# A change to a kernel

A Trainium2 kernel in Tile. Each change is traced through the code before it is run; then its result is given, and at the end why.

## The inputs

From the reference program:

~~~python
kernel_name = 'mk_metaformer_d2_conv_nchw128_67af74'
~~~

The reference program's inputs, by name, type and shape:

~~~text
x: float32 [4, 128, 128, 128]
L0_conv_w_off: float32 [18, 128, 3, 3]
L0_conv_w_conv: float32 [128, 128, 3, 3]
L0_ffn_router_w: float32 [128, 8]
L0_ffn_router_b: float32 [8]
L0_ffn_expert_w: float32 [8, 128, 128]
L0_ffn_expert_b: float32 [8, 128]
L1_conv_alphas: float32 [128, 128]
L1_conv_betas: float32 [128, 128]
L1_ffn_gate_w: float32 [64, 128]
L1_ffn_gate_b: float32 [64]
L1_ffn_weight1: float32 [64, 129, 512]
L1_ffn_weight2: float32 [64, 513, 128]
~~~

## The kernel

This version passes the check below. Parts that the changes do not touch are left out, as marked.

~~~python
from contextlib import ExitStack
import concourse.bass as bass
import concourse.tile as tile
from concourse import mybir
from concourse.masks import make_identity
from concourse._compat import with_exitstack
F32 = mybir.dt.float32
I32 = mybir.dt.int32
U32 = mybir.dt.uint32
AF = mybir.ActivationFunctionType
ALU = mybir.AluOpType
AX = mybir.AxisListType
PSUM = bass.MemoryType.PSUM
DRAM = bass.MemoryType.DRAM
P = 128
NB = 4
NTOK = P * P
E0 = 8
E1 = 64
HID = 512
NJ = HID // P
TOPK = 8
TAPS = 9
EPS_C = 1e-6
EPS_T = 1e-5
RB = 8
# ... lines 27 to 37 stand in the diff
    def __getattr__(self, name):
        issue = getattr(self.engine, name)
        def issued(*args, **kwargs):
            return self.tc.keep_in_program_order(issue(*args, **kwargs))
        return issued
class Engines:
    def __init__(self, tc):
        nc = tc.nc
# ... lines 46 to 51 stand in the diff
        y, z = 1 + 2 * g, 126 - 2 * g
        groups.append(([y, y + 1, z, z + 1], [3, 2, 1, 0], [(0, y, 2), (2, z, 2)]))
    groups.append(([63, 64, 65, 0], [2, 1, 0, 3], [(0, 63, 3), (3, 0, 1)]))
    return groups
@with_exitstack
def metaformer_kernel(
    ctx: ExitStack,
    tc: tile.TileContext,
    x: bass.AP,
    w_off: bass.AP,
    w_conv: bass.AP,
    router_w: bass.AP,
    router_b: bass.AP,
    expert_w: bass.AP,
    expert_b: bass.AP,
    alphas: bass.AP,
    gate_w: bass.AP,
    gate_b: bass.AP,
    weight1: bass.AP,
    weight2: bass.AP,
    out: bass.AP,
):
    nc = tc.nc
    out_cm = out.rearrange("b c h w -> b c (h w)")
    const = ctx.enter_context(tc.tile_pool(name="const", bufs=1))
    dram = ctx.enter_context(tc.tile_pool(name="dram", bufs=1, space=DRAM))
    ident = const.tile([P, P], F32, name="ident")
    make_identity(nc, ident)
    eps_c = const.tile([P, 1], F32, name="eps_c")
    nc.vector.memset(eps_c, EPS_C)
    eps_t = const.tile([P, 1], F32, name="eps_t")
    nc.vector.memset(eps_t, EPS_T)
    x2_d = dram.tile([NB * NTOK, P], F32, name="x2_d")
    log_d = [dram.tile([2 * E1, NTOK], F32, name=f"log_d{p}") for p in range(NB // 2)]
    def rstd_of(pool, mv, n, eps, tag):
        r = pool.tile([P, n], F32, name=f"{tag}_rs", tag=f"{tag}_rs")
        nc.scalar.activation(r, mv[:, :, 1], AF.Sqrt, bias=eps)
        nc.vector.reciprocal(r, r)
        return r
    def layernorm(pool, src, dst, n, eps, tag):
        st = pool.tile([P, n, 6], F32, name=f"{tag}_st", tag=f"{tag}_st")
        mv = pool.tile([P, n, 2], F32, name=f"{tag}_mv", tag=f"{tag}_mv")
        for i in range(n):
            nc.vector.bn_stats(st[:, i, :], src(i))
            nc.vector.bn_aggr(mv[:, i, :], st[:, i, :])
        r = rstd_of(pool, mv, n, eps, tag)
        nb = pool.tile([P, n], F32, name=f"{tag}_nb", tag=f"{tag}_nb")
        nc.vector.scalar_tensor_tensor(nb, mv[:, :, 0], -1.0, r, ALU.mult, ALU.mult)
        for i in range(n):
            nc.scalar.activation(
                dst(i), src(i), AF.Identity, bias=nb[:, i : i + 1], scale=r[:, i : i + 1]
            )
    with ExitStack() as main:
        wts = main.enter_context(tc.tile_pool(name="wts", bufs=1))
# ... lines 106 to 120 stand in the diff
                self.table = tabs.tile([TW * TC, 2 * P], F32, name=f"table{b}", tag="table")
# ... lines 122 to 131 stand in the diff
                    out=self.xc[t], in_=x[self.b, :, t * RB : (t + 1) * RB, :]
                )
            def border(self):
                eng.sync.dma_start(
                    out=self.grid[0:P, 0 : TC : TC - 1, :],
                    in_=zeros.rearrange("p (j e) -> p j e", j=2),
                )
                eng.sync.dma_start(
                    out=self.grid[P:TW, 0 : TC : TC - 1, :],
                    in_=zeros[0:1].rearrange("p (j e) -> p j e", j=2),
                )
        first = Image(0)
        first.load(0)
        first.load(1)
        woff_sb = wts.tile([P, TAPS, 32], F32, name="woff_sb")
        nc.vector.memset(woff_sb, 0.0)
        nc.sync.dma_start(out=woff_sb[:, :, 0 : 2 * TAPS], in_=w_off)
        wconv_sb = wts.tile([P, TAPS, P], F32, name="wconv_sb")
        nc.sync.dma_start(out=wconv_sb, in_=w_conv)
        rw_sb = wts.tile([P, E0], F32, name="rw_sb")
        nc.sync.dma_start(out=rw_sb, in_=router_w)
        rb_bc = wts.tile([P, E0], F32, name="rb_bc")
        nc.sync.dma_start(out=rb_bc, in_=router_b.unsqueeze(0).to_broadcast([P, E0]))
        ew_sb = wts.tile([P, E0, P], F32, name="ew_sb")
        nc.sync.dma_start(out=ew_sb, in_=expert_w.rearrange("e d c -> d e c"))
        eb_sb = wts.tile([4 * E0, 4, P], F32, name="eb_sb")
        nc.vector.memset(eb_sb, 0.0)
        for s in range(4):
            nc.sync.dma_start(out=eb_sb[s * E0 : (s + 1) * E0, s, :], in_=expert_b)
# ... lines 161 to 167 left out
        nc.sync.dma_start(out=gb_sb, in_=gate_b.unsqueeze(1))
        flip = wts.tile([P, P], F32, name="flip")
        nc.gpsimd.memset(flip, 0.0)
        for base in (0, -P):
            nc.gpsimd.affine_select(
                out=flip,
                in_=flip,
                compare_op=ALU.not_equal,
                fill=1.0,
                base=base,
                pattern=[[1, P]],
                channel_multiplier=1,
            )
        by_i = wts.tile([P, CB, 3, 3], I32, name="by_i")
        nc.gpsimd.iota(by_i, pattern=[[1, CB], [1, 3], [0, 3]], base=0, channel_multiplier=0)
        by = wts.tile([P, CB, TAPS], F32, name="by")
        nc.vector.tensor_copy(by, by_i.rearrange("p y a b -> p y (a b)"))
        bx_i = wts.tile([P, 3, 3], I32, name="bx_i")
        nc.gpsimd.iota(bx_i, pattern=[[0, 3], [1, 3]], base=0, channel_multiplier=1)
        bx = wts.tile([P, TAPS], F32, name="bx")
        nc.vector.tensor_copy(bx, bx_i.rearrange("p a b -> p (a b)"))
        e_i = wts.tile([P, E0], I32, name="e_i")
        nc.gpsimd.iota(e_i, pattern=[[1, E0]], base=0, channel_multiplier=0)
        e_f = wts.tile([P, E0], F32, name="e_f")
        nc.vector.tensor_copy(e_f, e_i)
        def stats_tile(pool, n, tag):
            return pool.tile([P, n, 2], F32, name=f"{tag}_mv", tag=f"{tag}_mv")
        def stats(pool, src, mv, tag):
            st = pool.tile([P, 6], F32, name=f"{tag}_st", tag=f"{tag}_st")
            eng.vector.bn_stats(st, src)
            eng.vector.bn_aggr(mv, st)
# ... lines 199 to 205 stand in the diff
            return r, nb
        def normalise(src, dst, n, rn):
            r, nb = rn
            for i in range(n):
                eng.scalar.activation(
                    dst(i), src(i), AF.Identity, bias=nb[:, i : i + 1], scale=r[:, i : i + 1]
                )
        def transposes(src, n, by=None):
            tr = bank([P, n, P], "tr")
            for i in range(n):
                if by is None:
                    eng.tensor.transpose(tr[:, i, :], src(i), ident)
                else:
                    eng.tensor.matmul(
# ... lines 220 to 226 stand in the diff
            if t == 0:
                eng.vector.memset(xp[:, 0:2, :], 0.0)
                eng.vector.memset(ent[:, 0, :], 0.0)
            if last:
                eng.vector.memset(xp[:, 2:3, :], 0.0)
                eng.vector.memset(ent[:, 1, :], 0.0)
            else:
                eng.vector.memset(xp[:, 2:, 0 : P + 2 : P + 1], 0.0)
                if t == 0 and 0 not in im.xc:
                    im.load(0)
# ... lines 237 to 274 stand in the diff
            )
# ... lines 276 to 304 stand in the diff
            for a, z in ((y0, cut), (cut, y1)):
                if z > a:
                    c = a // CB
                    if c not in im.off:
                        im.off[c] = pa.tile(
                            [P, CB, 2 * TAPS], F32, name=f"off{im.b}_{c}", tag="off"
                        )
                    i = a - (i0 - 1)
                    eng.vector.tensor_copy(
# ... lines 314 to 321 stand in the diff
            up = pt.tile([P, CB, TAPS], F32, name=f"up{which}", tag="up")
            w = pt.tile([P, 2, CB, TAPS], F32, name=f"w{which}", tag=f"w{which}")
# ... lines 324 to 337 stand in the diff
            off = im.off.pop(q).rearrange("p y (k d) -> p y k d", d=2)
            py = pt.tile([P, CB, TAPS], F32, name="py", tag="py")
            eng.vector.scalar_tensor_tensor(
                py, by, float(q * CB), off[:, :, :, 0], ALU.add, ALU.add
            )
            px = pt.tile([P, CB, TAPS], F32, name="px", tag="px")
# ... lines 344 to 350 stand in the diff
            eng.vector.tensor_copy(im.index[:, rows, :], xlo)
            im.weight[q] = pw.tile(
                [P, CB, TAPS, 4], F32, name=f"weight{im.b}_{q}", tag="weight", bufs=3 * P // CB // 2
# ... lines 354 to 378 stand in the diff
                self.rows, self.minus, self.runs = rows, minus, runs
            def begin(self):
# ... lines 381 to 437 stand in the diff
                            stop=(v == 3),
# ... lines 439 to 480 stand in the diff
            i8 = pb.tile([P, 4, E0], U32, name="i8", tag="i8")
            for s in range(4):
                eng.vector.max(out=m8[:, s, :], in_=lg[:, s, :])
# ... lines 484 to 498 stand in the diff
                oh.rearrange("p s j e -> p (s j) e"),
                e_f.unsqueeze(1).to_broadcast([P, 8, E0]),
# ... lines 501 to 506 stand in the diff
                share.rearrange("p s j -> p (s j)").unsqueeze(2).to_broadcast([P, 8, E0]),
                ALU.mult,
# ... lines 509 to 541 stand in the diff
                        pe[:, e, :],
                        gate[:, s, 4 * h + e : 4 * h + e + 1],
                        x1[:, s, :],
# ... lines 545 to 598 stand in the diff
                    out=log_d[b // 2][h : h + E1, y * P : (y + n) * P],
                    in_=lq[:, s : s + n, :].rearrange("p s c -> p (s c)"),
# ... lines 601 to 670 stand in the diff
    inv_sum = []
    poolT = keep.tile([P, E1, NB], F32, name="poolT")
    with ExitStack() as top:
        big = top.enter_context(tc.tile_pool(name="big", bufs=1))
        sm = top.enter_context(tc.tile_pool(name="sm", bufs=1))
        p_k = top.enter_context(tc.tile_pool(name="p_k", bufs=2, space=PSUM))
        for p in range(NB // 2):
            lo = keep.tile([P, NTOK], F32, name=f"chosen{p}")
            for h in range(4):
                c = slice(h * NTOK // 4, (h + 1) * NTOK // 4)
                nc.sync.dma_start(out=lo[:, c], in_=log_d[p][:, c])
            m8 = sm.tile([P, TOPK], F32, name="km8", tag="km8")
            nc.vector.max(out=m8, in_=lo)
            i8 = sm.tile([P, TOPK], U32, name="ki8", tag="ki8")
            nc.vector.max_index(out=i8, in_max=m8, in_values=lo)
            rest = big.tile([P, NTOK], F32, name="rest", tag="rest")
            nc.vector.match_replace(
                out=rest, in_to_replace=m8, in_values=lo, imm_value=LOWEST
            )
            nc.vector.tensor_tensor(rest, rest, lo, ALU.not_equal)
            nmax = sm.tile([P, 1], F32, name="nmax", tag="nmax")
            nc.vector.tensor_scalar(nmax, m8[:, 0:1], -1.0, None, ALU.mult)
            tot = sm.tile([P, 1], F32, name="tot", tag="tot")
            nc.scalar.activation(lo, lo, AF.Exp, bias=nmax, accum_out=tot)
            nc.vector.tensor_tensor(lo, lo, rest, ALU.mult)
            inv = keep.tile([P, 1], F32, name=f"inv{p}")
            nc.vector.reciprocal(inv, tot)
            chosen.append(lo)
            inv_sum.append(inv)
            val = sm.tile([P, TOPK], F32, name="val", tag="val")
            nc.scalar.activation(val, m8, AF.Exp, bias=nmax)
            nc.vector.tensor_scalar(val, val, inv, None, ALU.mult)
            base = sm.tile([P, 1], F32, name="base", tag="base")
            for h in range(2):
                nc.vector.memset(base[h * E1 : (h + 1) * E1], float((2 * p + h) * NTOK))
            fi = sm.tile([P, TOPK], F32, name="fi", tag="fi")
            nc.vector.tensor_copy(fi, i8)
            nc.vector.tensor_scalar(fi, fi, base, None, ALU.add)
# ... lines 709 to 711 left out
            for k in range(TOPK):
                nc.gpsimd.indirect_dma_start(
                    out=tok[:, k, :],
                    out_offset=None,
                    in_=x2_d,
                    in_offset=bass.IndirectOffsetOnAxis(ap=gi[:, k : k + 1], axis=0),
                )
            layernorm(sm, lambda i: tok[:, i, :], lambda i: tok[:, i, :], TOPK, eps_t, "k")
            nc.vector.tensor_tensor(
                tok, tok, val.unsqueeze(2).to_broadcast([P, TOPK, P]), ALU.mult
            )
            pooled = sm.tile([P, P], F32, name="pooled", tag="pooled")
            nc.vector.tensor_reduce(pooled, tok.rearrange("p k c -> p c k"), AX.X, ALU.add)
            pk = p_k.tile([P, 2, E1], F32, name="pk", tag="pk")
            nc.tensor.transpose(pk.rearrange("p b e -> p (b e)"), pooled, ident)
            nc.scalar.copy(
                poolT[:, :, 2 * p : 2 * p + 2], pk.rearrange("p b e -> p e b")
            )
    outT = keep.tile([P, NB, E1], F32, name="outT")
    with ExitStack() as ffn:
        wp = ffn.enter_context(tc.tile_pool(name="wp", bufs=2))
        fp = ffn.enter_context(tc.tile_pool(name="fp", bufs=1))
        p_h = ffn.enter_context(tc.tile_pool(name="p_h", bufs=2, space=PSUM))
        p_o = ffn.enter_context(tc.tile_pool(name="p_o", bufs=1, space=PSUM))
        p_b = ffn.enter_context(tc.tile_pool(name="p_b", bufs=2, space=PSUM))
# ... lines 737 to 741 left out
        for j in range(NJ):
            pbt = p_b.tile([P, E1], F32, name="pbt", tag="pbt")
            nc.tensor.transpose(pbt, b1[:, j * P : (j + 1) * P], ident[:E1, :E1])
# ... lines 745 to 747 left out
        nc.tensor.transpose(pbt, b2, ident[:E1, :E1])
        nc.vector.tensor_copy(b2T, pbt)
        EC = 4
        po = p_o.tile([P, E1, NB], F32, name="po2", tag="po2")
        for c in range(E1 // EC):
            ce = slice(c * EC, (c + 1) * EC)
# ... lines 754 to 761 left out
            ph = p_h.tile([P, EC, NJ, NB], F32, name="ph", tag="ph")
# ... lines 763 to 771 left out
            hb = wp.tile([P, EC * NJ, NB], F32, name="hb", tag="hb")
            nc.vector.tensor_tensor(
# ... lines 774 to 777 left out
                .unsqueeze(2)
                .to_broadcast([P, EC * NJ, NB]),
                ALU.add,
            )
            nc.scalar.activation(hb, hb, AF.Gelu)
            for e in range(EC):
                for j in range(NJ):
                    nc.tensor.matmul(
                        po[:, c * EC + e, :],
# ... lines 787 to 791 left out
        nc.vector.tensor_tensor(
            outT.rearrange("p b e -> p e b"),
            po,
            b2T.unsqueeze(2).to_broadcast([P, E1, NB]),
            ALU.add,
        )
    with ExitStack() as fin:
        fi = fin.enter_context(tc.tile_pool(name="fin", bufs=3))
        fo = fin.enter_context(tc.tile_pool(name="fo", bufs=1))
        p_f = fin.enter_context(tc.tile_pool(name="p_f", bufs=4, space=PSUM))
        for p in range(NB // 2):
            px = p_f.tile([P, P], F32, name="px2", tag="pf")
            nc.tensor.transpose(
                px, outT[:, 2 * p : 2 * p + 2, :].rearrange("p b e -> p (b e)"), ident
            )
            for h in range(2):
# ... lines 808 to 810 left out
                part = slice(h * E1, (h + 1) * E1)
                nc.vector.tensor_scalar(
                    mine[part], px[part], inv_sum[p][part], None, ALU.mult
                )
                for t in range(P // RB):
                    xt = fi.tile([P, RB, P], F32, name="xt", tag="xt")
                    r0 = b * NTOK + t * RB * P
                    nc.sync.dma_start(
                        out=xt,
                        in_=x2_d[r0 : r0 + RB * P, :].rearrange("(y x) c -> x y c", x=P),
                    )
                    ob = fi.tile([P, RB, P], F32, name="ob", tag="ob")
                    for g in range(RB // 4):
                        c0 = (t * RB + 4 * g) * P
# ... lines 825 to 832 left out
                        for i in range(4):
                            nc.tensor.matmul(
                                pf[:, i, :],
                                lhsT=xt[:, 4 * g + i, :],
                                rhs=ident,
# ... lines 838 to 842 left out
                        else:
                            nc.scalar.copy(ob[:, 4 * g : 4 * g + 4, :], pf)
                    nc.scalar.dma_start(
                        out=out_cm[b, :, t * RB * P : (t + 1) * RB * P],
                        in_=ob.rearrange("p y x -> p (y x)"),
                    )
def kernel(**inputs):
    import numpy as np
    import concourse.bacc as bacc
    from concourse.bass_utils import run_bass_kernel_spmd
    w_off = inputs["L0_conv_w_off"].transpose(1, 2, 3, 0).reshape(P, TAPS, 2 * TAPS)
    w_conv = inputs["L0_conv_w_conv"].transpose(1, 2, 3, 0).reshape(P, TAPS, P)
# ... lines 855 to 870 left out
    for name, a in given.items():
        a = np.ascontiguousarray(a)
        arrays[f"in_{name}"] = a
        args.append(
            nc.dram_tensor(
                f"in_{name}", a.shape, mybir.dt.from_np(a.dtype), kind="ExternalInput"
            ).ap()
        )
    args.append(nc.dram_tensor("out_0", (NB, P, P, P), F32, kind="ExternalOutput").ap())
# ... lines 880 to 883 left out
~~~

## The check

Each version is built for the chip and then run in the instruction-level simulator with its race detector on. The run must end, and the outputs must be finite and agree with the reference within bounds. A version can fail by a data race, a semaphore race, a deadlock, NaN or inf, wrong values, a read of memory that it has not written, or a refusal by the build. The simulator fills memory that was never written with NaN and refuses most reads of bytes that still belong to an earlier tile. Tile gives a tile its slot at its first write; tiles of one tag take their slots in the order in which the code first writes them, while other ready work may be reordered; a deadlock over slots is found when the kernel is built.

## Change 1, to the kernel above

~~~diff
--- before.py
+++ after.py
@@ -27,11 +27,12 @@
 CB = 16
 TW = P + 1
 TC = P + 2
-SPARE = 12
+AHEAD = 9
+FILLS = 3
+BLOCK = 56
 LOWEST = -3.0e38
-HALFWAY = "halfway"
+FILL = "fill"
 DONE = "done"
-PIECES = 229
 class InOrder:
     def __init__(self, tc, engine):
         self.tc, self.engine = tc, engine
@@ -46,6 +47,32 @@
         self.tensor, self.vector = InOrder(tc, nc.tensor), InOrder(tc, nc.vector)
         self.scalar, self.gpsimd = InOrder(tc, nc.scalar), InOrder(tc, nc.gpsimd)
         self.sync = InOrder(tc, nc.sync)
+class Turns:
+    def __init__(self):
+        self.slot = 0
+        self.hop = 1
+        self.jobs = []
+    def start(self, job):
+        self.jobs.append([job, self.slot, False])
+    def resume(self, one):
+        what = next(one[0], DONE)
+        if what is DONE:
+            self.jobs.remove(one)
+            return False
+        one[2] = what is FILL
+        one[1] = self.slot + (0 if one[2] else what)
+        return True
+    def steps(self):
+        for one in self.jobs[:]:
+            while one[1] <= self.slot and not one[2]:
+                if not self.resume(one):
+                    break
+    def fills(self, room):
+        for one in self.jobs[:]:
+            while one[2] and room > 0:
+                room -= 1
+                if not self.resume(one):
+                    break
 def row_groups():
     groups = []
     for g in range(31):
@@ -106,15 +133,17 @@
         pa = main.enter_context(tc.tile_pool(name="pa", bufs=2))
         pt = main.enter_context(tc.tile_pool(name="pt", bufs=1))
         pw = main.enter_context(tc.tile_pool(name="pw", bufs=2))
-        pg = main.enter_context(tc.tile_pool(name="pg", bufs=3))
+        pg = main.enter_context(tc.tile_pool(name="pg", bufs=AHEAD))
         pb = main.enter_context(tc.tile_pool(name="pb", bufs=2))
-        p_x = main.enter_context(tc.tile_pool(name="p_x", bufs=4, space=PSUM))
-        p_t = main.enter_context(tc.tile_pool(name="p_t", bufs=3, space=PSUM))
-        p_cv = main.enter_context(tc.tile_pool(name="p_cv", bufs=1, space=PSUM))
+        p_x = main.enter_context(tc.tile_pool(name="p_x", bufs=2 * FILLS, space=PSUM))
+        p_s = main.enter_context(tc.tile_pool(name="p_s", bufs=1, space=PSUM))
         tabs = main.enter_context(tc.tile_pool(name="tabs", bufs=2, space=DRAM))
         def bank(shape, name):
             return p_x.tile(shape, F32, name=name, tag="bank")
         eng = Engines(tc)
+        turns = Turns()
+        sums = p_s.tile([P, 4, P], F32, name="sums")
+        small = p_s.tile([P, 4 * P], F32, name="small")
         class Image:
             def __init__(self, b):
                 self.b = b
@@ -122,10 +151,11 @@
                 self.grid = self.table.rearrange("(i j) e -> i j e", j=TC)
                 self.index = pw.tile([P, P, TAPS], I32, name=f"index{b}", tag="index")
                 self.weight = {}
-                self.xp = None
-                self.ent = None
                 self.off = {}
                 self.xc = {}
+                self.tails = {}
+                self.normed = 0
+                self.done = 0
             def load(self, t):
                 self.xc[t] = pa.tile([P, RB, P], F32, name="xc", tag="xc")
                 eng.sync.dma_start(
@@ -199,7 +229,7 @@
         def scales(pool, mv, n, eps, tag):
             r = pool.tile([P, n], F32, name=f"{tag}_rs", tag=f"{tag}_rs")
             eng.scalar.activation(r, mv[:, :, 1], AF.Sqrt, bias=eps)
-            yield
+            yield 1
             eng.vector.reciprocal(r, r)
             nb = pool.tile([P, n], F32, name=f"{tag}_nb", tag=f"{tag}_nb")
             eng.vector.scalar_tensor_tensor(nb, mv[:, :, 0], -1.0, r, ALU.mult, ALU.mult)
@@ -220,7 +250,9 @@
                         tr[:, i, :], lhsT=src(i), rhs=by, is_transpose=True, start=True, stop=True
                     )
             return tr
-        def block(im, t, together):
+        def block(im, t):
+            while im.done < t - 1:
+                yield 1
             last = t == P // RB
             xp = pa.tile([P, RB + 2, P + 2], F32, name=f"xp{im.b}_{t}", tag="xp")
             ent = pa.tile([P, RB + 1, P], F32, name=f"ent{im.b}_{t}", tag="ent")
@@ -237,38 +269,47 @@
                 xc = im.xc.pop(t)
                 if (t + 1) * RB < P and t + 1 not in im.xc:
                     im.load(t + 1)
+            im.tails[t] = (ent[:, RB, :], xp[:, RB : RB + 2, :])
+            halves = []
             def half(h):
+                yield FILL
                 tr = transposes(lambda i: xc[:, 4 * h + i, :], 4)
-                yield
+                yield turns.hop
+                raw = pa.tile([P, 4, P], F32, name="raw", tag="raw")
+                eng.scalar.copy(raw, tr)
+                yield 1
                 mv = stats_tile(pa, 4, "a")
                 for i in range(4):
-                    stats(pa, tr[:, i, :], mv[:, i, :], "a")
+                    stats(pa, raw[:, i, :], mv[:, i, :], "a")
+                    if i == 1 and turns.hop > 1:
+                        yield 1
+                yield 1
                 rn = yield from scales(pa, mv, 4, eps_c, "a")
-                yield
-                normalise(lambda i: tr[:, i, :], lambda i: ent[:, 1 + 4 * h + i, :], 4, rn)
-                yield
+                yield 1
+                normalise(lambda i: raw[:, i, :], lambda i: ent[:, 1 + 4 * h + i, :], 4, rn)
+                yield 1
+                yield FILL
                 tr = transposes(lambda i: ent[:, 1 + 4 * h + i, :], 4)
-                yield
+                yield turns.hop
                 eng.scalar.copy(xp[:, 2 + 4 * h : 6 + 4 * h, 1 : P + 1], tr)
+                halves.append(h)
             if not last:
-                yield
-                if together:
-                    pair = [half(0), half(1)]
-                    while pair:
-                        pair = [one for one in pair if next(one, DONE) is not DONE]
-                        if pair:
-                            yield
-                else:
-                    yield from half(0)
-                    yield from half(1)
+                yield 1
+                turns.start(half(0))
+                yield turns.hop
+                turns.start(half(1))
+                while len(halves) < 2:
+                    yield 1
+            while im.normed < t:
+                yield 1
             if t > 0:
-                eng.scalar.copy(ent[:, 0, :], im.ent)
-                eng.scalar.copy(xp[:, 0:2, :], im.xp[:, RB : RB + 2, :])
-            im.xp = xp
+                before = im.tails.pop(t - 1)
+                eng.scalar.copy(ent[:, 0, :], before[0])
+                eng.scalar.copy(xp[:, 0:2, :], before[1])
+            im.normed = t + 1
             n = 1 if last else RB
             i0 = t * RB
-            im.ent = ent[:, RB, :]
-            yield
+            yield 1
             pairs = ent[:, 0:2, :].rearrange("p i c -> p (i c)").unsqueeze(1)
             pairs = bass.AP(
                 pairs.tensor, pairs.offset, [pairs.ap[0], [P, n], [1, 2 * P]]
@@ -276,29 +317,34 @@
             eng.sync.dma_start(
                 out=im.grid[i0 : i0 + n, 1 : P + 1, :].rearrange("i x e -> x i e"), in_=pairs
             )
-            yield HALFWAY
+            while im.done < t:
+                yield 1
             m = 1 if last else 2
-            po = bank([P, 2, P], "po")
-            for k in range(TAPS):
-                for j in range(1 if last else 4):
-                    y = j + k // 3
-                    eng.tensor.matmul(
-                        po[32 * j : 32 * j + 32, 0:m, :],
-                        lhsT=woff_sb[:, k, :],
-                        rhs=xp[:, y : y + 4 * m - 3 : 4, k % 3 : k % 3 + P],
-                        start=(k == 0),
-                        stop=(k == TAPS - 1),
-                    )
-                if k % 3 == 2:
-                    yield
             q = 32 if last else P
             os = pa.tile([P, 2, P], F32, name="os", tag="os")
-            eng.scalar.copy(os[0:q, 0:m, :], po[0:q, 0:m, :])
-            yield
+            for i in range(m):
+                po = small[:, 2 * P : 3 * P]
+                for k in range(TAPS):
+                    for j in range(1 if last else 4):
+                        y = j + k // 3 + 4 * i
+                        eng.tensor.matmul(
+                            po[32 * j : 32 * j + 32, :],
+                            lhsT=woff_sb[:, k, :],
+                            rhs=xp[:, y, k % 3 : k % 3 + P],
+                            start=(k == 0),
+                            stop=(k == TAPS - 1),
+                        )
+                    if k % 3 == 2 and k + 1 < TAPS and turns.hop > 1:
+                        yield 1
+                yield turns.hop
+                eng.scalar.copy(os[0:q, i, :], po[0:q, :])
+            im.done = t + 1
+            yield 1
+            yield FILL
             tr = bank([P, 2, P], "tr")
             for i in range(m):
                 eng.tensor.transpose(tr[:, i, 0:q], os[0:q, i, :], ident[0:q, 0:q])
-            yield
+            yield turns.hop
             o = tr.rearrange("p i (j o) -> p (i j) o", o=32)
             y0, y1 = max(i0 - 1, 0), i0 - 1 + n
             cut = min(y1, (y0 // CB + 1) * CB)
@@ -314,8 +360,9 @@
                         im.off[c][:, a % CB : a % CB + z - a, :], o[:, i : i + z - a, 0 : 2 * TAPS]
                     )
             if y1 % CB == 0 or (y0 // CB) != (y1 - 1) // CB:
-                yield
+                yield 1
                 yield from positions(im, y0 // CB)
+            im.left -= 1
         def axis_of(pos, which):
             lo = pt.tile([P, CB, TAPS], F32, name=f"lo{which}", tag=f"lo{which}")
             li = pt.tile([P, CB, TAPS], I32, name=f"li{which}", tag="li")
@@ -324,14 +371,14 @@
             eng.vector.tensor_scalar(pos, pos, 0.0, float(TW), ALU.max, ALU.min)
             eng.vector.tensor_copy(li, pos)
             eng.vector.tensor_copy(lo, li)
-            yield
+            yield 1
             eng.vector.tensor_tensor(up, lo, pos, ALU.is_gt)
             eng.vector.tensor_tensor(lo, lo, up, ALU.subtract)
             eng.vector.tensor_scalar(lo, lo, float(TW - 1), None, ALU.min)
-            yield
+            yield 1
             eng.vector.tensor_tensor(w[:, 1], pos, lo, ALU.subtract)
             eng.vector.tensor_scalar(w[:, 0], w[:, 1], -1.0, 1.0, ALU.mult, ALU.add)
-            yield
+            yield 1
             return lo, w
         def positions(im, q):
             rows = slice(q * CB, (q + 1) * CB)
@@ -344,7 +391,7 @@
             eng.vector.tensor_tensor(
                 px, off[:, :, :, 1], bx.unsqueeze(1).to_broadcast([P, CB, TAPS]), ALU.add
             )
-            yield
+            yield 1
             ylo, wy = yield from axis_of(py, "y")
             xlo, wx = yield from axis_of(px, "x")
             eng.vector.scalar_tensor_tensor(xlo, ylo, float(TC), xlo, ALU.mult, ALU.add)
@@ -354,25 +401,17 @@
             )
             for s in range(4):
                 if s % 2 == 0:
-                    yield
+                    yield 1
                 eng.vector.tensor_tensor(
                     im.weight[q][:, :, :, s], wy[:, s % 2], wx[:, s // 2], ALU.mult
                 )
-        def table_of(im, together):
-            under_way = []
+        def table_of(im, pitch):
+            base = turns.slot
+            im.left = P // RB + 1
             for t in range(P // RB + 1):
-                under_way.append(block(im, t, together))
-                halfway = False
-                while not halfway:
-                    for one in list(under_way):
-                        try:
-                            halfway = next(one) == HALFWAY or halfway
-                        except StopIteration:
-                            under_way.remove(one)
-                    yield
-            for one in under_way:
-                for _ in one:
-                    yield
+                while turns.slot < base + int(t * pitch):
+                    yield 1
+                turns.start(block(im, t))
         class Group:
             def __init__(self, im, rows, minus, runs):
                 self.im, self.b = im, im.b
@@ -381,57 +420,63 @@
                 self.xg = pb.tile([P, 4, P], F32, name="xg", tag="xg")
                 for s, y, n in self.runs:
                     eng.sync.dma_start(out=self.xg[:, s : s + n, :], in_=x[self.b, :, y : y + n, :])
-            def sums(self):
-                self.pc = p_cv.tile([P, 4, P], F32, name="pc", tag="pc")
-                self.x1 = pb.tile([P, 4, P], F32, name="x1", tag="x1", bufs=6)
-                self.mv = stats_tile(pb, 4, "b")
+            def pair(self, h):
+                yield turns.hop
+                if h == 0:
+                    self.x1 = pb.tile([P, 4, P], F32, name="x1", tag="x1", bufs=7)
+                    self.mv = stats_tile(pb, 4, "b")
+                eng.scalar.copy(self.x1[:, 2 * h : 2 * h + 2, :], sums[:, 2 * h : 2 * h + 2, :])
+                for s in (2 * h, 2 * h + 1):
+                    yield 1
+                    stats(pb, self.x1[:, s, :], self.mv[:, s, :], "b")
+                if h == 1:
+                    yield 1
+                    turns.start(mixed(self))
         class Row:
             def __init__(self, group, s):
                 self.group, self.s = group, s
                 self.y = group.rows[s]
-            def gather(self):
-                self.g = pg.tile([P, TAPS, 4, P], F32, name="g", tag="g")
-                for k in range(TAPS):
-                    eng.gpsimd.indirect_dma_start(
-                        out=self.g[:, k].rearrange("p s c -> p (s c)"),
-                        out_offset=None,
-                        in_=self.group.im.table,
-                        in_offset=bass.IndirectOffsetOnAxis(
-                            ap=self.group.im.index[:, self.y, k : k + 1], axis=0
-                        ),
-                    )
+            def weights(self):
+                self.w = small[:, 4 * TAPS * self.s : 4 * TAPS * (self.s + 1)]
+                w = self.group.im.weight[self.y // CB]
+                eng.scalar.copy(self.w, w[:, self.y % CB].rearrange("p k s -> p (k s)"))
         class Chunk:
             def __init__(self, row, k0):
                 self.row, self.k0 = row, k0
                 self.shared = k0 > 0
-            def weights(self):
-                self.tr = p_t.tile([P, 4, P], F32, name="trg", tag="trg")
-                w, y = self.row.group.im.weight[self.row.y // CB], self.row.y
+            def gather(self):
+                self.g = pg.tile([P, 3, 4, P], F32, name="g", tag="g")
+                for i in range(3):
+                    k = self.k0 + i
+                    eng.gpsimd.indirect_dma_start(
+                        out=self.g[:, i].rearrange("p s c -> p (s c)"),
+                        out_offset=None,
+                        in_=self.row.group.im.table,
+                        in_offset=bass.IndirectOffsetOnAxis(
+                            ap=self.row.group.im.index[:, self.row.y, k : k + 1], axis=0
+                        ),
+                    )
+            def weighted(self):
                 n = 2 if self.shared else 3
-                self.w = self.tr[:, 3, 0 : 4 * n]
-                eng.scalar.copy(
-                    self.w,
-                    w[:, y % CB, self.k0 : self.k0 + n, :].rearrange("p k s -> p (k s)"),
-                )
-            def weighted(self):
-                k = slice(self.k0, self.k0 + (2 if self.shared else 3))
-                gf = self.row.g[:, k].rearrange("p k s c -> p (k s) c")
+                gf = self.g[:, 0:n].rearrange("p k s c -> p (k s) c")
+                w = self.row.w[:, 4 * self.k0 : 4 * (self.k0 + n)]
                 eng.vector.tensor_tensor(
-                    gf, gf, self.w.unsqueeze(2).to_broadcast(list(gf.shape)), ALU.mult
+                    gf, gf, w.unsqueeze(2).to_broadcast(list(gf.shape)), ALU.mult
                 )
             def weighted_too(self):
-                g, y = self.row.g[:, self.k0 + 2], self.row.y
+                g, y = self.g[:, 2], self.row.y
                 w = self.row.group.im.weight[y // CB]
                 for v in range(4):
                     eng.scalar.activation(
                         g[:, v, :], g[:, v, :], AF.Copy, scale=w[:, y % CB, self.k0 + 2, v : v + 1]
                     )
             def summed(self):
+                self.tr = bank([P, 3, P], "trg")
                 for i in range(3):
                     for v in range(4):
                         eng.tensor.matmul(
                             self.tr[:, i, :],
-                            lhsT=self.row.g[:, self.k0 + i, v, :],
+                            lhsT=self.g[:, i, v, :],
                             rhs=ident,
                             is_transpose=True,
                             start=(v == 0),
@@ -439,42 +484,44 @@
                         )
             def moved(self):
                 self.sT = pb.tile([P, 3, P], F32, name="sT", tag="sT", bufs=3)
-                eng.scalar.copy(self.sT, self.tr[:, 0:3, :])
+                eng.scalar.copy(self.sT, self.tr)
             def convolved(self):
                 group, s = self.row.group, self.row.s
-                pc = group.pc[:, s, :]
                 if self.k0 == 0:
-                    eng.tensor.matmul(pc, lhsT=group.xg[:, s, :], rhs=ident, start=True, stop=False)
+                    eng.tensor.matmul(
+                        sums[:, s, :],
+                        lhsT=group.xg[:, s, :],
+                        rhs=ident,
+                        start=True,
+                        stop=False,
+                    )
                 for i in range(3):
                     eng.tensor.matmul(
-                        pc,
+                        sums[:, s, :],
                         lhsT=self.sT[:, i, :],
                         rhs=wconv_sb[:, self.k0 + i, :],
                         start=False,
                         stop=(self.k0 + i == TAPS - 1),
                     )
-            def kept(self):
-                group, s = self.row.group, self.row.s
-                eng.scalar.copy(group.x1[:, s, :], group.pc[:, s, :])
-            def measured(self):
-                group, s = self.row.group, self.row.s
-                stats(pb, group.x1[:, s, :], group.mv[:, s, :], "b")
+                if self.k0 + 3 == TAPS and s % 2 == 1:
+                    turns.start(group.pair(s // 2))
         def mixed(group):
             b, x1, minus, runs = group.b, group.x1, group.minus, group.runs
             rn = yield from scales(pb, group.mv, 4, eps_t, "b")
-            yield
+            yield 1
             tn = pb.tile([P, 4, P], F32, name="tn", tag="tn")
             normalise(lambda i: x1[:, i, :], lambda i: tn[:, i, :], 4, rn)
-            yield
+            yield 1
+            yield FILL
             tr = transposes(lambda i: tn[:, i, :], 4)
-            yield
+            yield turns.hop
             tnT = pb.tile([P, 4, P], F32, name="tnT", tag="tnT", bufs=3)
             eng.scalar.copy(tnT, tr)
-            yield
-            pl = bank([P, 4, E0], "pl")
+            yield 1
+            pl = small[:, 2 * P - 4 * E0 : 2 * P].rearrange("p (s e) -> p s e", e=E0)
             for s in range(4):
                 eng.tensor.matmul(pl[:, s, :], lhsT=tnT[:, s, :], rhs=rw_sb, start=True, stop=True)
-            yield
+            yield turns.hop
             lg = pb.tile([P, 4, E0], F32, name="lg", tag="lg")
             eng.vector.tensor_tensor(lg, pl, rb_bc.unsqueeze(1).to_broadcast([P, 4, E0]), ALU.add)
             m8 = pb.tile([P, 4, E0], F32, name="m8", tag="m8")
@@ -484,15 +531,15 @@
             share = pb.tile([P, 4, 2], F32, name="share", tag="share")
             e2 = pb.tile([P, 4], F32, name="e2", tag="e2")
             eng.vector.tensor_tensor(e2, m8[:, :, 1], m8[:, :, 0], ALU.subtract)
+            yield 1
             eng.scalar.activation(e2, e2, AF.Exp)
-            yield
             for s in range(4):
                 eng.vector.max_index(out=i8[:, s, :], in_max=m8[:, s, :], in_values=lg[:, s, :])
             ix = pb.tile([P, 4, 2], F32, name="ix", tag="ix")
             eng.vector.tensor_copy(ix, i8[:, :, 0:2])
+            yield 1
             eng.vector.tensor_scalar(share[:, :, 0], e2, 1.0, None, ALU.add)
             eng.vector.reciprocal(share[:, :, 0], share[:, :, 0])
-            yield
             eng.vector.tensor_tensor(share[:, :, 1], e2, share[:, :, 0], ALU.mult)
             oh = pb.tile([P, 4, 2, E0], F32, name="oh", tag="oh")
             eng.vector.tensor_tensor(
@@ -501,6 +548,7 @@
                 ix.rearrange("p s j -> p (s j)").unsqueeze(2).to_broadcast([P, 8, E0]),
                 ALU.is_equal,
             )
+            yield 1
             eng.vector.tensor_tensor(
                 oh.rearrange("p s j e -> p (s j) e"),
                 oh.rearrange("p s j e -> p (s j) e"),
@@ -509,33 +557,39 @@
             )
             gate = pb.tile([P, 4, E0], F32, name="gate", tag="gate")
             eng.vector.tensor_tensor(gate, oh[:, :, 0, :], oh[:, :, 1, :], ALU.add)
-            yield
-            pg_t = bank([4 * E0, P], "pg_t")
+            yield 1
+            pg_t = small[0 : 4 * E0, 3 * P : 4 * P]
             eng.tensor.transpose(pg_t, gate.rearrange("p s e -> p (s e)"), ident)
-            yield
+            yield turns.hop
             gT = pb.tile([4 * E0, P], F32, name="gT", tag="gT")
             eng.scalar.copy(gT, pg_t)
-            yield
-            pbias = bank([P, 4, P], "pbias")
-            eng.tensor.matmul(pbias, lhsT=gT, rhs=eb_sb, start=True, stop=True)
-            yield
-            eng.vector.tensor_tensor(x1, x1, pbias, ALU.add)
-            def expert_half(n):
-                pe = bank([P, 4, P], "pe")
-                h = n % 2
-                eng.tensor.matmul(
-                    pe,
-                    lhsT=tnT[:, n // 2, :],
-                    rhs=ew_sb[:, 4 * h : 4 * h + 4, :],
-                    start=True,
-                    stop=True,
-                )
-                return pe
+            yield 1
+            filled = []
+            def experts():
+                for n in range(9):
+                    yield FILL
+                    pe = bank([P, 4, P], "pe")
+                    h = (n - 1) % 2
+                    eng.tensor.matmul(
+                        pe,
+                        lhsT=tnT[:, (n - 1) // 2, :] if n else gT,
+                        rhs=ew_sb[:, 4 * h : 4 * h + 4, :] if n else eb_sb,
+                        start=True,
+                        stop=True,
+                    )
+                    filled.append((turns.slot + turns.hop, pe))
+                    yield 1
+            turns.start(experts())
             mv = stats_tile(pb, 4, "c")
-            pe = expert_half(0)
-            for n in range(8):
-                yield
-                s, h = n // 2, n % 2
+            for n in range(9):
+                yield 1
+                while not filled or filled[0][0] > turns.slot:
+                    yield 1
+                pe = filled.pop(0)[1]
+                if n == 0:
+                    eng.vector.tensor_tensor(x1, x1, pe, ALU.add)
+                    continue
+                s, h = (n - 1) // 2, (n - 1) % 2
                 for e in range(4):
                     eng.vector.scalar_tensor_tensor(
                         x1[:, s, :],
@@ -545,54 +599,59 @@
                         ALU.mult,
                         ALU.add,
                     )
-                pe = expert_half(n + 1) if n < 7 else None
                 if h == 1:
                     stats(pb, x1[:, s, :], mv[:, s, :], "c")
+            yield 1
             rn = yield from scales(pb, mv, 4, eps_c, "c")
-            yield
+            yield 1
             xn1 = pb.tile([P, 4, P], F32, name="xn1", tag="xn1")
             normalise(lambda i: x1[:, i, :], lambda i: xn1[:, i, :], 4, rn)
-            yield
+            yield 1
+            yield FILL
             tr = transposes(lambda i: xn1[:, i, :], 4, by=flip)
-            yield
+            yield turns.hop
             xfT = pb.tile([P, 4, P], F32, name="xfT", tag="xfT")
             eng.scalar.copy(xfT, tr)
-            yield
+            yield 1
+            yield FILL
             ps = bank([P, 4, P], "ps")
             for s in range(4):
                 eng.tensor.matmul(
                     ps[:, s, :], lhsT=xfT[:, minus[s], :], rhs=aT_sb, start=True, stop=True
                 )
-            yield
+            yield turns.hop
             x2 = pb.tile([P, 4, P], F32, name="x2", tag="x2", bufs=3)
             eng.vector.tensor_tensor(x2, ps, x1, ALU.add)
             mv = stats_tile(pb, 4, "d")
             for s in range(4):
-                if s == 2:
-                    yield
+                if s % 2 == 0:
+                    yield 1
                 stats(pb, x2[:, s, :], mv[:, s, :], "d")
+            yield 1
             rn = yield from scales(pb, mv, 4, eps_t, "d")
-            yield
             for s, y, n in runs:
                 r0 = b * NTOK + y * P
                 eng.sync.dma_start(
                     out=x2_d[r0 : r0 + n * P, :].rearrange("(y x) c -> x y c", x=P),
                     in_=x2[:, s : s + n, :],
                 )
+            yield 1
             tn2 = pb.tile([P, 4, P], F32, name="tn2", tag="tn")
             normalise(lambda i: x2[:, i, :], lambda i: tn2[:, i, :], 4, rn)
-            yield
+            yield 1
+            yield FILL
             tr = transposes(lambda i: tn2[:, i, :], 4)
-            yield
+            yield turns.hop
             tn2T = pb.tile([P, 4, P], F32, name="tn2T", tag="tn2T")
             eng.scalar.copy(tn2T, tr)
-            yield
+            yield 1
+            yield FILL
             pq = bank([E1, 4, P], "pq")
             eng.tensor.matmul(pq, lhsT=gwT_sb, rhs=tn2T, start=True, stop=True)
-            yield
+            yield turns.hop
             lq = pb.tile([E1, 4, P], F32, name="lq", tag="lq")
             eng.scalar.activation(lq, pq, AF.Identity, bias=gb_sb)
-            yield
+            yield 1
             h = (b % 2) * E1
             for s, y, n in runs:
                 eng.sync.dma_start(
@@ -601,70 +660,58 @@
                 )
         groups = row_groups()
         slots = len(groups) * 12
+        total = NB * slots
+        images = {0: first}
         first.border()
-        for _ in table_of(first, together=True):
-            pass
-        images = [first]
-        rows = []
-        for b in range(NB):
-            for rows_of, minus, runs in groups:
-                rows.append((b, rows_of, minus, runs))
-        under_way = []
-        chunks = []
-        def grown():
-            for b, rows_of, minus, runs in rows:
-                group = Group(images[b], rows_of, minus, runs)
-                group.begin()
-                for s in range(4):
-                    row = Row(group, s)
-                    row.gather()
-                    for k0 in range(0, TAPS, 3):
-                        yield Chunk(row, k0)
-        source = grown()
-        ahead = [next(source)]
-        past = [None] * 6
-        n = 0
-        total = NB * slots
-        pieces = None
-        done = 0
-        while n < total or any(past) or under_way:
+        turns.start(table_of(first, pitch=5))
+        while turns.jobs:
+            turns.steps()
+            turns.fills(2 * FILLS)
+            turns.slot += 1
+        def in_turn():
+            for b in range(NB):
+                for rows_of, minus, runs in groups:
+                    if b in images and images[b].left:
+                        raise ValueError("a table is late")
+                    group = Group(images[b], rows_of, minus, runs)
+                    group.begin()
+                    for s in range(4):
+                        row = Row(group, s)
+                        for k0 in range(0, TAPS, 3):
+                            chunk = Chunk(row, k0)
+                            chunk.gather()
+                            yield chunk
+        source = in_turn()
+        chunk = [next(source) for _ in range(AHEAD)]
+        turns.hop = 2
+        start = turns.slot + 2
+        chunk[0].row.weights()
+        n = -1
+        while n < total + 3 or turns.jobs:
+            turns.slot = start + n
             b, k = divmod(n, slots)
-            if k == 0 and b + 1 < NB and n < total:
-                images.append(Image(b + 1))
+            if k == 0 and b + 1 < NB:
+                images[b + 1] = Image(b + 1)
                 images[b + 1].border()
-                pieces, done = table_of(images[b + 1], together=False), 0
-            if pieces is not None and n < total:
-                while pieces is not None and done * (slots - SPARE) < PIECES * (k + 1):
-                    done += 1
-                    if next(pieces, DONE) is DONE:
-                        pieces = None
-            coming = ahead.pop(0) if n < total else None
+                pitch = (slots - AHEAD - BLOCK) / (P // RB)
+                turns.start(table_of(images[b + 1], pitch))
             if n + 1 < total:
-                ahead.append(next(source))
-            past = [coming] + past[:5]
-            weighted, summed, moved, convolved, kept, measured = past
-            if weighted is not None:
-                weighted.weights()
-                weighted.weighted()
-            if summed is not None:
-                summed.summed()
-            if moved is not None:
-                moved.moved()
-            if kept is not None and kept.k0 + 3 == TAPS:
-                kept.kept()
-            if weighted is not None and weighted.shared:
-                weighted.weighted_too()
-            if measured is not None and measured.k0 + 3 == TAPS:
-                measured.measured()
-                if measured.row.s == 3:
-                    under_way.append(mixed(measured.row.group))
-            for one in list(under_way):
-                if next(one, DONE) is DONE:
-                    under_way.remove(one)
-            if convolved is not None:
-                if convolved.k0 == 0 and convolved.row.s == 0:
-                    convolved.row.group.sums()
-                convolved.convolved()
+                chunk[n + 1].weighted()
+            if 0 <= n - 2 < total:
+                chunk[n - 2].moved()
+            turns.steps()
+            if n + 3 < total and (n + 3) % 3 == 0 and n >= 0:
+                chunk[n + 3].row.weights()
+            if n + 1 < total and chunk[n + 1].shared:
+                chunk[n + 1].weighted_too()
+            if 0 <= n < total:
+                chunk[n].summed()
+            turns.fills(FILLS - 1)
+            if 0 <= n - 2 < total:
+                chunk[n - 2].convolved()
+                chunk[n - 2] = None
+            if 0 <= n and len(chunk) < total:
+                chunk.append(next(source))
             n += 1
     keep = ctx.enter_context(tc.tile_pool(name="keep", bufs=1))
     chosen = []
~~~

### Trace

1. Hunks in order.
   - Constants `AHEAD=9`, `FILLS=3`, `BLOCK=56`; class `Turns`, a build-time job list.
   - Pools: `pg` 9 slots, `p_x` 6 banks under tag `bank`, `p_s` with `sums` and `small`, one bank each; `p_t` and `p_cv` go.
   - `Image`: `tails`, `normed`, `done`, `left`.
   - `block`/`half`: new tile `raw`; `po` moves to `small[:, 2 * P : 3 * P]`, one row set per `i`.
   - `axis_of`, `positions`: plain `yield 1`. `table_of`: blocks started by pitch.
   - `Group.pair` copies `sums` to `x1` (7 slots). `Row.weights` writes `small` columns 36s..36s+35. `Chunk` gathers three taps into its own `g`.
   - `mixed`: `pl` in `small` columns 224..255, `pg_t` in columns 384..511 on partitions 0..31; `experts` fills banks.
   - Main loop driven by `n` and `turns.slot`.

2. Space. PSUM: 2*3 + 2 = 8 banks of 2 KiB, exactly the eight. `small` columns 0..143, 224..255, 256..383 and 384..511 are disjoint. `pg`: 9 * 3*4*128*4 = 55296 bytes, against 3 * 18432 = 55296 before. `raw` adds 4 KiB and `x1` 2 KiB; the total cannot be formed from the printed lines.

3. Gather ring. Could chunk 9 overwrite chunk 0 too early? At n=0, `chunk[n].summed()` is issued before `chunk.append(next(source))`, and the slot is reused only after its release. `convolved` needs `sT`, not `g`. Closed by that order.

4. Weights. `chunk[0].row.weights()` runs before the loop; at n=0 `chunk[3].row.weights()`, and chunk 3 is weighted at n=2. Row s is rewritten four rows later, after its readers. The writers are ACT writes, which change no written-bits.

5. `sums`. Each s opens with start=True at k0=0, after the earlier row's `stop` at k0=6. No two groups are open together; cleared bits leave data. For G=0, `pair(0)` starts at slot 7 (chunk 5 + 2), copies at 10, and `sums[:, 0]` is next written at slot 14. Nothing is lost there.

6. `small` on TensorE. Three users pass through it: `po` (accumulating nine taps), `pl` (start=True) and `pg_t` (transpose). The Trainium skill's PSUM page states that a first matmul clears the bits of the whole 2 KiB bank on the quadrants it writes, so an open group's next matmul overwrites. Question: can `pl` or `pg_t` be issued while `po` is open? `if k % 3 == 2 and k + 1 < TAPS and turns.hop > 1: yield 1` spreads `po` over three slots W, W+1, W+2 in the main loop. In the first table hop is 1, so `po` is unbroken there. The timing has to be run.

7. Mixed timing, with slots written as n. Group G's last chunk is 12G+11, convolved at 12G+13, where `pair(1)` starts. It runs first at 12G+14 (`yield turns.hop`), copies at +16, does stats at +17 and +18, and starts `mixed` at +19. `mixed`: Sqrt +20, rest of `scales` +21, `normalise` +22, FILL and transposes +23, `tnT` +25, `pl` +26, `lg` +28, Exp +29, share +30, gate +31, `pg_t` +32.

8. Block timing, image 1. `pitch = (384 - 9 - 56) / 16 = 19.9375`; base is n=0. Block t is started at int(19.9375t) and first runs at S, one later: S = 1, 20, 40, 60, 80, 100, ..., 320. `half(0)` starts at S+1, first runs at S+2 (FILL), `raw` S+4, stats S+5 and S+6, Sqrt S+7, S+8, normalise S+9, FILL S+10, copy S+12. `half(1)` is two later, ending at S+14. The block precedes the halves in `jobs`, so it sees both at S+15, then runs `po` for i=0 at S+16, 17, 18 and for i=1 at S+20, 21, 22.

9. Middle slots. Clearing slots are 26 and 32 mod 12, thus 2 and 8. S mod 6 is 1, 2, 4, 0, 2, 4, 0, ..., so S+17 and S+21 are never 2 mod 6. Nominally the middle slots miss. The edges need job order.

10. Edge W, t=2: S=40, W=56. G=2: `pg_t` at 24+32=56, the same slot. Job order: block 2 was started at slot 39, `mixed` of group 2 at 43, and `steps` walks `jobs` in start order. So at slot 56 TensorE gets taps 0..2 of `po` on all four quadrants, then `eng.tensor.transpose(pg_t, ...)` on partitions 0..31, and at slot 57 taps 3..5.

11. Could FILL waits shift this? Each slot gives room 2. At slot 47, where group 2 transposes, group 0's experts ended at 44 and group 1's begin at 48; no wait. Block 2's fills: at 42 and 44 one expert fill competes; at 50 `mixed` of group 0 and the half precede group 1's experts in `jobs`, so the half gets the second place; at 52 the half again precedes those experts (started 47). Block 1 has `done=2` by about slot 44, so `while im.done < t` holds nothing. The coincidence at 56 stands.

12. Effect. `po[0:32]` (j=0) holds taps 0..2 with bits set; `pg_t` writes the same quadrant and bank. The FP32 transpose is an ordinary first matmul in flag terms (`transposes` itself passes `start=True` with `is_transpose`); its default flags in the helper are not printed. Bits in columns 256..383 clear. Tap 3 has start=False and overwrites; taps 0..2 are lost for that row of image 1 (table row 15). `InOrder` and Tile's same-bank ordering keep this order; they cannot restore bits.

13. Repeats. t=5: S=100, W=116=12*7+32, nominally the same. For i=1, S=60 gives W=80=12*4+32. At S=20, `pl` falls on S+18=38, after the block's last taps, and harms nothing.

14. Remaining places. `x1` lives about 45 slots against 12 per group, so 7 slots suffice. `images[b].left` reaches zero near slot 341, before the check at about 375. `mixed` waits on `filled`, to which `experts` appends each bank with an entry slot, so it ends. No NaN source appears: offsets are finite and positions are clipped to 0..TW.

15. Weighing. The bit clearing is fixed by build-time order, the same on every schedule. Forecast: the run ends with finite outputs, and rows with lost offset taps sample wrong places, so values differ. Doubt remains over the transpose helper's flags and the size of the offset error.

Verdict before the run: it gives wrong values (chance of passing: 17 in 100).

### Result

The version deadlocked.

~~~text
DeadlockException: Deadlock detected!
Tile xp0_3_494 (needed by I-496, InstMemset from kernel.py::42) is waiting for a slot of tag 'xp' of pool 'pa' (bufs=2); all of that tag's slots are held by xp0_1_200, xp0_2_373.
If the tiles on a line above must be live at the same time, raise bufs= for their tag or give some of them another tag.
  line 927, in kernel: with tile.TileContext(nc) as tc:
~~~

## Trying a fix

`InstMemset` into `xp0_3` finds both `xp` slots held by `xp0_1` and `xp0_2`. With the first table's block 0 at slot S, block 1 sets `done` to 2 at S+19 and block 3 starts. Block 2, let in at S+14, reads `im.tails[1]` only at S+25, after VectorE stats queued behind the memset. The gate added by the change, `while im.done < t - 1`, counts taps, not that copy. A repair can also wait for `normed` to reach t; a third slot would spend uncounted SBUF. `ent` has the same lifetime, so this gate covers it. Trace steps 10 to 12 hold a second fault: `pg_t` at slot 56 clears the bits of the open `po`. A flag makes `pl` and `pg_t` wait and keeps the spread.

~~~diff
--- before.py
+++ after.py
@@ -53,4 +53,5 @@
         self.hop = 1
         self.jobs = []
+        self.open = False
     def start(self, job):
         self.jobs.append([job, self.slot, False])
@@ -252,5 +253,5 @@
             return tr
         def block(im, t):
-            while im.done < t - 1:
+            while im.done < t - 1 or im.normed < t:
                 yield 1
             last = t == P // RB
@@ -325,4 +326,5 @@
             for i in range(m):
                 po = small[:, 2 * P : 3 * P]
+                turns.open = True
                 for k in range(TAPS):
                     for j in range(1 if last else 4):
@@ -337,4 +339,5 @@
                     if k % 3 == 2 and k + 1 < TAPS and turns.hop > 1:
                         yield 1
+                turns.open = False
                 yield turns.hop
                 eng.scalar.copy(os[0:q, i, :], po[0:q, :])
@@ -519,4 +522,6 @@
             eng.scalar.copy(tnT, tr)
             yield 1
+            while turns.open:
+                yield 1
             pl = small[:, 2 * P - 4 * E0 : 2 * P].rearrange("p (s e) -> p s e", e=E0)
             for s in range(4):
@@ -559,4 +564,6 @@
             eng.vector.tensor_tensor(gate, oh[:, :, 0, :], oh[:, :, 1, :], ALU.add)
             yield 1
+            while turns.open:
+                yield 1
             pg_t = small[0 : 4 * E0, 3 * P : 4 * P]
             eng.tensor.transpose(pg_t, gate.rearrange("p s e -> p (s e)"), ident)
~~~

Every reader of block t-2's `xp` and `ent` is now issued before block t's first write, and no foreign matmul enters an open `po`. In the main loop `normed` advances at S+15 against a pitch near 20, so tables still end near slot 341, before the check at 375. The waits delay `mixed` by at most about two slots. The SBUF total, with `raw` and a seventh `x1`, remains uncounted and is the chief risk. Chance of passing: 77 in 100.

The patched version passed the check.

The run confirms that the patched build ends and its outputs pass; the patched version was not run on a chip. For the check, the `normed` gate cures the slot fault. Its price is overlap: block t now waits until block t-1's halves are done, so the first table falls further behind `pitch=5`, which the old gate already missed at block 2. The `open` flag, never tested alone, may delay `pg_t`. A third slot for `xp` and `ent` would be another place to mend, if SBUF has the room, which is not counted here.

## Why change 1 failed

A gate for reusing a slot must not let in the new tile's first write while a reader of the old tile still depends on work issued behind that write: `InOrder` keeps program order, so the write stands in front of all later work on its engine. Waiting until every reader is issued is enough. Before the change, each block's tail copy was issued before its `HALFWAY`, and `table_of` added the next block only after that.

The second rule is the PSUM one that trace step 6 takes from the Trainium skill: between the first and last matmul of an accumulation group, no other first matmul may be issued in the same bank and quadrants. Before the change, `po`, `pl` and `pg_t` were separate tiles from `bank`, so no two live ones shared a bank.

On a chip. The build stops while the instructions are being ordered, so no program exists and nothing reaches a chip.

The trace in hindsight. No step visited tag `xp`. Step 2 counted PSUM, `pg` and the bytes of `raw`, but not how long a tile of tag `xp` holds one of the two slots that `pa` gives it. Steps 8 to 11 timed only the table of image 1, and step 11's "`while im.done < t` holds nothing" left the other gate, `while im.done < t - 1`, untested in the first table. Step 15 is false where it forecasts that the run ends with finite outputs: the build stopped in a deadlock.

The printed code sufficed: `im.tails[t]` shows that the next block still reads the tile, and the slots of the first table can be counted as step 8 counts those of image 1.

The forecast's own fault, `pg_t` clearing bits under an open `po` group, recounts as stated: 56 = 40 + 16 = 24 + 32. No run showed it, since the build stopped first, and that `pg_t` clears the bits rests on the flags of the transpose helper, which are not printed. The patched version does not have it: `pl` and `pg_t` wait while `turns.open` is set.

To carry over. When interleaved jobs share a small tag and issue in program order, list the last reader of each tile, including a copy made by the next job, and check that the gate for reusing the slot waits for that reader to be issued wherever the reader depends on work behind the new tile's first write. Run the gate by hand in every scheduling mode, here the hop 1 table as well as the main loop.
